# A change to a kernel

A Trainium2 kernel in raw Bass. Each change is traced through the code before it is run; then its result is given, and at the end why.

## The inputs

From the reference program:

~~~python
kernel_name = 'mk_xattn_ffn_d4_seqx_r8_8e31cc'
~~~

The reference program's inputs, by name, type and shape:

~~~text
x: float32 [32, 128, 128]
ctx_2048: float32 [32, 128, 256]
itok_Bx1_68_817: int32 [32, 1]
mask_BxS2_if0: int32 [32, 128]
mask_BxS2_ik0: int32 [32, 128]
mask_BxS2_fk1: float32 [32, 128]
L0_xattn_b: float32 [128]
L0_ffn_w1: float32 [8, 128, 512]
L0_ffn_w2: float32 [8, 512, 128]
L1_xattn_W_in: float32 [128, 128]
L1_xattn_b_in: float32 [128]
L1_xattn_g_res: float32 [128]
L1_xattn_g_init: float32 [256]
L1_ffn_attention_mask: float32 [4, 1, 512, 512]
L1_ffn_position_ids: int32 [4, 512]
L1_ffn_router_w: float32 [128, 1]
L1_ffn_router_b: float32 [1]
L1_ffn_wq: float32 [128, 128]
L1_ffn_wk: float32 [128, 128]
L1_ffn_wv: float32 [128, 128]
L1_ffn_wo: float32 [128, 128]
L1_ffn_w1: float32 [128, 512]
L1_ffn_w2: float32 [512, 128]
L1_ffn_ln1: float32 [128]
L1_ffn_ln2: float32 [128]
L2_xattn_b: float32 [1]
L2_ffn_w1: float32 [512, 128]
L2_ffn_conv_w: float32 [512, 1, 3]
L2_ffn_conv_b: float32 [512]
L2_ffn_w2: float32 [128, 512]
L3_xattn_W_src: float32 [256, 256]
L3_xattn_b_src: float32 [256]
L3_xattn_W_tgt: float32 [128, 128]
L3_xattn_b_tgt: float32 [128]
L3_xattn_W_out: float32 [128, 256]
L3_xattn_b_out: float32 [128]
L3_ffn_norm1_w: float32 [128]
L3_ffn_norm2_w: float32 [128]
L3_ffn_Wq: float32 [128, 128]
L3_ffn_Wdkv: float32 [64, 128]
L3_ffn_Wuk: float32 [128, 64]
L3_ffn_Wuv: float32 [128, 64]
L3_ffn_Wo: float32 [128, 128]
L3_ffn_ln_g: float32 [64]
L3_ffn_ln_b: float32 [64]
L3_ffn_gate_w: float32 [4, 128]
L3_ffn_gate_b: float32 [4]
L3_ffn_W1: float32 [4, 512, 128]
L3_ffn_b1: float32 [4, 512]
L3_ffn_W2: float32 [4, 128, 512]
L3_ffn_b2: float32 [4, 128]
~~~

## The kernel

This version passes the check below. Parts that the changes do not touch are left out, as marked.

~~~python
import itertools
from contextlib import ExitStack
import numpy as np
import concourse.bass as bass
from concourse import mybir
F32 = mybir.dt.float32
BF16 = mybir.dt.bfloat16
I32 = mybir.dt.int32
ALU = mybir.AluOpType
ACT = mybir.ActivationFunctionType
AX = mybir.AxisListType
B, S, D = 32, 128, 128
# ... lines 13 to 16 left out
COL_TILES = 8
LATENT = 64
TILES, PER_TILE, SLOTS = 4, 8, 16
KEPT = int(0.125 * S) - 1
RING = 4
# ... lines 22 to 29 left out
    last = max(lag for lag, _ in work)
# ... lines 31 to 38 left out
def wait_reuse(engine, signal, item, depth, per_item=1):
# ... lines 40 to 42 left out
    engine.wait_ge(semaphore, item * per_item + (begun - (depth - 1) * per_item))
class Link:
    def __init__(self, engine, signal, item, per_item):
        self.engine, self.per_item, self.n = engine, per_item, 0
        self.sem, begun = signal
# ... lines 48 to 71 left out
class Seq:
    def __init__(self, engine, signal, counts):
        self.engine, self.sem, self.counts = engine, signal, counts
# ... lines 75 to 77 left out
    def count(self, instruction):
        self.counts[self.sem] = self.counts.get(self.sem, 0) + 1
        instruction.then_inc(self.sem, 1)
    def end(self):
        self.engine.wait_ge(self.sem, self.counts[self.sem])
BIASES = ("L0", "L2", "L3")
def build(nc, t_in, out):
    with ExitStack() as ctx_:
        sems = {}
        def sem(name):
            if name not in sems:
                sems[name] = ctx_.enter_context(nc.semaphore(name))
            return sems[name]
        begun = {}
        def after(name, n=0):
            return sem(name), n + begun.get(name, 0)
# ... lines 94 to 99 left out
        ident = sb("ident", [128, 128])
# ... lines 101 to 112 left out
        ps = ctx_.enter_context(nc.psum_tensor("ps", [128, 8, 512], F32))
# ... lines 114 to 119 left out
        sel_bias = sb("sel_bias", [128, 128], BF16)
# ... lines 121 to 123 left out
        probs = sb("probs", [128, 2, 16 * 128])
        v_wide = sb("v_wide", [128, 2, COL_TILES * 82])
        pv_pick = sb("pv_pick", [128, 2, 72])
        pv = sb("pv", [128, 2, 256])
        row32 = sb("row32", [128, 2, 128])
        neg_max = sb("neg_max", [128, RING, 16])
# ... lines 130 to 132 left out
        o_sb = sb("o_sb", [128, 2, 128])
        oT = sb("oT", [128, 2, 128])
# ... lines 135 to 145 left out
        def v_tile(slot, heads, tile, i):
            at = tile * 82 + 32 * i if heads == 16 else tile * 32
            return v_wide[:, slot, at:at + 32]
        moments_taken = {}
        def moments_vector(dve, kind, stats=None, n=B, beside=None):
# ... lines 151 to 176 left out
            dve.sem_inc(sem("variance"), 1)
# ... lines 178 to 182 left out
        def table_for(act, function):
            act.wait_ge(sem("ones_set"), 1)
            at = moments_taken["table"] = moments_taken.get("table", -1) + 1
# ... lines 186 to 191 left out
        def norm(dst, b, k=None):
            return nc.vector.tensor_scalar(dst, x_all[:, b, :], mean_all[:, bass.ts(b, 1)], inv_all[:, bass.ts(b, 1)],
                                           ALU.subtract, ALU.mult)
        def measure(dve, updated, b, rows=x_all):
            dve.wait_ge(updated[0], updated[1] + b + 1)
            nc.vector.bn_stats(stats_all[:, b, :], rows[:, b, :]).then_inc(sem("measured"), 1)
        def parts_of(heads):
            dh = D // heads
            per = 32 // dh
            return dh, per, per * 128
        TURN_LAG = {True: 8, False: 6}
        def turned_max(post):
# ... lines 204 to 214 stand in the diff
            return 3 + (4 * b + (g + 2) % 4) % 3 if BANKS[L] == "ring" else 2 + g % 2
        def attention_counts(L, count, heads, post):
            once = ([] if post else ["q_row"]) + ["nm_split", "v_ready", "q_masked", "kT_ready", "nmT_ready", "weighted", "pv_ready",
                    "o_scaled", "x_updated", "nm_link", "o_link"]
# ... lines 219 to 226 stand in the diff
            if L in BIASES:
                counts["early_nmT"] = 2
            return counts
        def done(engine, name, item, count, each=1):
            if isinstance(item, int):
                if item < 0:
                    return
                item = min(item, count - 1)
            engine.wait_ge(*after(name, (item + 1) * each))
        def attention_vector(dve, L, count, heads, normalise, post):
            dh, per, N = parts_of(heads)
            H2 = heads // 2
            mask_at = 0 if heads == 16 else 4
            heads_mask = hmask[:, mask_at:mask_at + per].unsqueeze(2).broadcast_to([128, per, 128])
            if normalise:
# ... lines 242 to 247 stand in the diff
                        dve.wait_ge(*after("raw_scores", b * 4 + g + 1))
                        nc.vector.tensor_reduce(neg_max[:, k, per * g:per * g + per],
                                                ps[:, raw_bank(L, b, g), 0:N].rearrange("p (h k) -> p h k", h=per),
                                                AX.X, ALU.max, negate=True).then_inc(sem("max_taken"), 1)
                    return
                dve.wait_ge(*after("raw_scores", b * 2 + (u + 1)))
                nc.vector.tensor_reduce(neg_max[:, k, H2 * u:H2 * u + H2].rearrange("p (a h) -> p a h", a=2),
                                        ps[:, 4 * u:4 * u + 2, 0:N].rearrange("p a (h k) -> p a h k", h=per),
                                        AX.X, ALU.max, negate=True).then_inc(sem("max_taken"), 1)
            def take_qT(b, k):
                dve.wait_ge(*after("first_turned", b + 1))
                if not post:
                    if b < 2:
# ... lines 261 to 267 stand in the diff
            def take_kT(b, k):
                dve.wait_ge(*after("first_turned", b + 1))
                if normalise:
                    nc.vector.tensor_scalar(kT[:, k, :], ps[:, 6, 128:256],
                                            k_scale[:, 0 if L == "L0" else 1, bass.ts(b, 1)], None,
                                            ALU.mult).then_inc(sem("kT_ready"), 1)
                elif L == "L1":
                    nc.vector.tensor_scalar(kT[:, k, :], ps[:, 6, 128:256], 8 ** -0.5, None,
                                            ALU.mult).then_inc(sem("kT_ready"), 1)
                else:
                    nc.vector.tensor_copy(kT[:, k, :], ps[:, 6, 128:256]).then_inc(sem("kT_ready"), 1)
            def take_oT(b, k):
                dve.wait_ge(*after("first_turned", b + 7))
                nc.vector.tensor_copy(oT[:, k % 2, :], ps[:, 6, 256:384]).then_inc(sem("oT_ready"), 1)
            def take_o(b, k):
# ... lines 283 to 285 left out
                dve.wait_ge(*after("last_turned", b + 6))
# ... lines 287 to 294 left out
                nc.vector.tensor_tensor(o, got[:, :, 0:dh], inv_den[:, k % 2, 0:heads].unsqueeze(2).broadcast_to(
                    [128, heads, dh]), ALU.mult).then_inc(sem("o_scaled"), 1)
            def add_post(b, k):
                dve.wait_ge(*after("first_turned", b + 8))
                stream = {"L1": x1_tiles, "L3": x_all, "L4": z_all}[L]
                dst = stream[:, b, :]
                nc.vector.tensor_tensor(dst, dst, ps[:, 6, 384:512], ALU.add).then_inc(sem("x_updated"), 1)
                if count == B:
                    measure(dve, after("x_updated"), b, stream)
                else:
                    dve.wait_ge(*after("x_updated", b + 1))
                    nc.vector.bn_stats(stat[:, b, :], x1_tiles[:, b, :]).then_inc(sem("tile_measured"), 1)
            batches = iter(range(B))
            def pass_on():
                for b in itertools.islice(batches, 3):
                    nc.vector.scalar_tensor_tensor(x_all[:, b, :], q_all[:, b, :], keep[:, b:b + 1], x_all[:, b, :],
                                                   ALU.mult, ALU.add).then_inc(sem("ga_passed"), 1)
            def step(items):
                def at(lag, stage, *more):
# ... lines 314 to 324 stand in the diff
                if L == "L1":
                    pass_on()
                if not post:
                    at(7, lambda b, k: measure(dve, after("x_updated"), b))
            whole_steps(dve, count, 8 if post else 7, step)
        def attention_gpsimd(pool, L, count, heads, raw):
            dh, per, N = parts_of(heads)
            post = not raw
            def copy_rows(b, k):
                if L == "L0":
# ... lines 335 to 342 left out
            def split_max(b, k):
# ... lines 344 to 347 left out
                pool.wait_ge(*after("max_taken", (b + 1) * raw_jobs(L)))
                done(pool, max_turned(post), b - 2, count)
                link(nc.gpsimd.tensor_copy(spots[:, :, :, 0], nm))
                nc.gpsimd.tensor_tensor(spots[:, :, :, 1], nm, spots[:, :, :, 0], ALU.subtract
                                        ).then_inc(sem("nm_split"), 1)
                link.end()
            def copy_v(b, k):
                src = ctx_all[:, b, D:C] if raw else kv_all[:, b, D:C]
                done(pool, "weighted", b - 2, count)
                nc.gpsimd.tensor_copy(v_blocks(k % 2, heads)[:, :, 0:dh],
                                      src.rearrange("p (h d) -> p h d", h=heads)).then_inc(sem("v_ready"), 1)
            def add_o(b, k):
                pool.wait_ge(*after("o_scaled", b + 1))
                nc.gpsimd.tensor_tensor(x_all[:, b, :], x_all[:, b, :], o_sb[:, k % 2, :],
                                        ALU.add).then_inc(sem("x_updated"), 1)
            def cut(b, k, u):
                part = probs[:, k % 2, 8 * u * 128:8 * (u + 1) * 128].rearrange("p (h q) -> p h q", h=8)
                pool.wait_ge(*after("probs_ready", (b * 2 + (2 - u)) * (final_jobs(L) // 2)))
# ... lines 366 to 373 left out
            if L == "L4":
                work += [(4, lambda b, k: cut(b, k, 1))]
            steps(pool, count, work)
        def attention_scalar(act, L, count, heads, raw, post):
            dh, per, N = parts_of(heads)
            def norm_q(b, k):
                if isinstance(b, int) and b == 0:
                    act.wait_ge(sem("shift_ready"), 1 if L == "L0" else 2)
                done(act, "first_turned", b - 2, count)
                nc.scalar.activation(row32[:, k % 2, :], x_all[:, b, :], ACT.Identity, bias=shift_all[:, bass.ts(b, 1)],
# ... lines 384 to 392 stand in the diff
                nc.scalar.activation(nmT[:, slot, :], turned_max(post), ACT.Copy).then_inc(sem("early_nmT"), 1)
# ... lines 394 to 399 stand in the diff
                        nc.scalar.activation(probs[:, k % 2, N * g:N * (g + 1)], ps[:, final_bank(L, b, g), 0:N],
                                             ACT.Exp, bias=bias).then_inc(sem("probs_ready"), 1)
                    return
                act.wait_ge(*after("scores", b * 2 + (2 - u)))
                nc.scalar.activation(probs[:, k % 2, 2 * N * u:2 * N * (u + 1)].rearrange("p (a n) -> p a n", a=2),
                                     ps[:, 2:4, 0:N], ACT.Exp, bias=bias).then_inc(sem("probs_ready"), 1)
            def take_pv(b, k):
                act.wait_ge(*after("weighted", b + 1))
                done(act, "last_turned", b + (6 - 2 - 1), count + TURN_LAG[post] - 1)
                nc.scalar.activation(pv[:, k % 2, :], ps[:, 7, 0:256], ACT.Copy).then_inc(sem("pv_ready"), 1)
            def square(b, k):
                context_loaded(act, b)
                if b >= 8:
                    act.wait_ge(sem("squares"), b - 7)
                nc.scalar.activation(q_all[:, 16 + 2 * (b % 8):18 + 2 * (b % 8), :].rearrange("p a d -> p (a d)"),
                                     ctx_all[:, b, :], ACT.Square, accum_out=ctx_sq[:, b:b + 1]
                                     ).then_inc(sem("squares"), 1)
            def step(items):
# ... lines 418 to 430 stand in the diff
            table_for(act, ACT.Exp)
            whole_steps(act, count, 5, step)
        def attention_tensor(pe, L, count, heads, mask_parts, mask, post_w):
            dh, per, N = parts_of(heads)
            post = post_w is not None
            raw = not post
            def query_rows(b, k):
                return row32[:, k % 2, :] if raw else qk_tiles[:, b, 0:128] if L == "L1" else q_all[:, b, :]
            def key_rows(b):
                return ctx_all[:, b, 0:D] if raw else qk_tiles[:, b, 128:256] if L == "L1" else kv_all[:, b, 0:D]
            cut_later = L == "L4"
            four = [128, per, 128]
            def raw_free(b, g):
                if raw_jobs(L) == 4:
                    if 4 * b + g >= 3:
                        pe.wait_ge(*after("max_taken", 4 * b + g - 2))
                elif b and g % 2 == 0:
                    pe.wait_ge(*after("max_taken", (b - 1) * 2 + g // 2 + 1))
            def final_free(b, g):
                if final_jobs(L) == 4:
                    job, held = 4 * b + (g + 2) % 4, 3 if BANKS[L] == "ring" else 2
                    if job >= held:
                        pe.wait_ge(*after("probs_ready", job - held + 1))
                elif g == 0:
                    pe.wait_ge(*after("probs_ready", b * 2 + 1))
                elif g == 2:
                    done(pe, "probs_ready", b - 1, count, 2)
            def rows_of(g):
# ... lines 459 to 486 stand in the diff
                        nc.tensor.matmul(dst, kT[rows_of(g), k, :], qTm[rows_of(g), k, 0:N],
# ... lines 488 to 513 stand in the diff
                    raw_free(b, a)
                    for part in range(mask_parts):
                        for j in range(4):
                            nc.tensor.matmul(ps[32 * j:32 * j + 32, raw_bank(L, b, a), 0:N], identb[:, 32 * j:32 * j + 32],
                                             mask(k, part).unsqueeze(1).broadcast_to(four), start=part == 0, stop=False,
                                             skip_group_check=True)
            def mask_whole(b, k):
                for a in range(2):
                    raw_free(b, 2 + a)
                    for part in range(mask_parts):
                        nc.tensor.matmul(ps[:, raw_bank(L, b, 2 + a), 0:N], identb[:], mask(k, part).unsqueeze(1).broadcast_to(four),
                                         start=part == 0, stop=False, skip_group_check=True)
            G, W, deep = heads // 2, heads // 2 * (dh + 1), heads // COL_TILES
            def turns(items):
                def item(lag):
                    return items[lag] if lag in items else None
                ahead = next(iter(items.items()))
                at_one = ahead[1][0] + ahead[0] - 1
                def max_read():
                    done(pe, "nmT_ready", at_one - 3, count)
                    if L in BIASES and at_one in (1, 2):
                        pe.wait_ge(*after("early_nmT", at_one))
                early = L in BIASES and at_one < 2
                def turn_max(last):
                    if not (item(3) or early):
                        return last
                    if L in BIASES and item(1):
                        done(pe, "bias_set", item(1)[0], count)
                    if item(3):
# ... lines 543 to 590 stand in the diff
                if post:
                    done(pe, "nmT_ready", b + 2, count)
                done(pe, "o_scaled", b - 1, count)
# ... lines 594 to 600 stand in the diff
                            last = nc.tensor.matmul(ps[32 * j:32 * j + 32, 7, 128 * half:128 * half + 128],
                                                    v_tile(k % 2, heads, 4 * half + j, i),
                                                    probs[:, k % 2, 128 * h:128 * h + 128], start=i == 0,
# ... lines 604 to 611 stand in the diff
                    mask_whole(*items[2])
                if 2 in items or 4 in items:
                    halves(items.get(2), items.get(4), 1)
                if 5 in items:
                    weighted(*items[5])
                if mask_parts and 1 in items:
                    mask_strips(*items[1])
                if L == "L0" and min(items) >= 3:
                    sum_products(pe, min(items) - 3)
            whole_steps(pe, count, TURN_LAG[post], step)
# ... lines 622 to 699 left out
        def turn_rows(pe):
            def stage(b, k):
                pe.wait_ge(*after("normed", b + 1))
                wait_reuse(pe, after("rowT"), b, 2)
                nc.tensor.transpose(ps[:, k % 2, 0:128], row32[:, k % 2, :], ident[:]).then_inc(sem("turned"), 1)
            return stage
        def turn_x(pe):
            def stage(b, k):
                wait_reuse(pe, after("rowT"), b, 2)
                nc.tensor.transpose(ps[:, k % 2, 0:128], x_all[:, b, :], ident[:]).then_inc(sem("turned"), 1)
# ... lines 710 to 717 left out
        def bias_spot(c, n=1):
            bank, at = ((0, 0), (0, 128), (0, 256), (0, 384), (1, 0), (1, 128), (1, 256), (1, 384), (2, 384))[c]
            return ps[0:3, bank, at:at + 128 * n]
        def sum_products(pe, part):
            if part == 0:
                pe.wait_ge(sem("l0_weights"), 32)
                pe.wait_ge(*after("max_taken", raw_jobs("L0") * B))
# ... lines 725 to 749 left out
        def ffn0_tensor(pe):
            def multiply(b, k):
                pe.wait_ge(*after("rowT", b + 1))
                wait_reuse(pe, after("added"), b, RING)
# ... lines 754 to 827 left out
        def depool_tensor(pe):
# ... lines 829 to 833 left out
            def counts(b, k):
# ... lines 835 to 843 left out
            def total(b, k):
# ... lines 845 to 848 left out
                dst = ps[:, 2 + k % 2, 0:128]
# ... lines 850 to 853 left out
            def turn(b, k):
                pe.wait_ge(*after("normed", b + 1))
                wait_reuse(pe, after("rowT"), b, 1)
                nc.tensor.transpose(ps[:, 0, 0:128], row32[:, k % 2, :], ident[:]).then_inc(sem("turned"), 1)
            steps(pe, B, [(0, ends), (2, counts), (4, matrix), (4, turn), (5, total)])
        xd_all = q_all
        def route_vector(dve):
# ... lines 861 to 879 left out
            dve.sem_inc(sem("ga_angles"), 1)
            def weigh(b, k):
                dve.wait_ge(sem("rt_normed"), b + 1)
                wait_reuse(dve, (sem("rt_weighed"), 0), b, RING)
# ... lines 884 to 888 left out
            dve.sem_inc(sem("rt_wcol"), 1)
            wT, left, top, code = (route_row[:, 128 * i:128 * i + 128] for i in range(4))
            first, second = route_top[:, 0:8], route_top[:, 8:16]
# ... lines 892 to 903 left out
            dve.sem_inc(sem("rt_coded"), 1)
# ... lines 905 to 914 left out
        def route_tensor(pe):
            pe.wait_ge(sem("rt_wcol"), 1)
            nc.tensor.matmul(ps[0:B, 4, 0:128], wcol[:], ident[:], start=True, stop=True).then_inc(sem("rt_wT"), 1)
# ... lines 918 to 1037 left out
        def expand_tensor(pe):
            for o in range(2):
                for T in range(TILES):
                    pairs = pick_pair[:, o, 4 * T:4 * T + 4, :].rearrange("p h n -> p (h n)")
# ... lines 1042 to 1152 left out
        def bit_tensor(pe):
            def hidden(b, k):
                pe.wait_ge(*after("rowT", b + 1))
                wait_reuse(pe, after("bt_silu"), b, 2)
                dst = ps[:, 2 + k % 2, :]
# ... lines 1158 to 1200 left out
        def cross_tensor(pe):
# ... lines 1202 to 1207 left out
            def queries(b, k):
                pe.wait_ge(*after("rowT", b + 1))
                wait_reuse(pe, after("cr_q"), b, 2)
                dst = ps[:, 4 + k % 2, 0:256]
                nc.tensor.matmul(dst, onesb[0:3, :], bias_rows[:, 384:640], start=True, stop=False)
                nc.tensor.matmul(dst, rowT[:, k % 2, :], w_tgt[:], start=False, stop=True).then_inc(sem("used"), 1)
            def keys(b, k):
                pe.wait_ge(sem("cr_ctxT"), b + 1)
                wait_reuse(pe, after("cr_kv_taken"), b, 2)
                dst = ps[:, 6 + k % 2, 0:256]
# ... lines 1218 to 1227 left out
        def latent_vector(dve):
# ... lines 1229 to 1232 left out
            def query(b, k):
# ... lines 1234 to 1236 left out
                half = turned_halves[:, k, :]
# ... lines 1238 to 1263 left out
            def key(b, k):
                dve.wait_ge(sem("la_kv"), b + 1)
                wait_reuse(dve, after("la_k"), b, RING)
                half, src = turned_halves[:, k, :], ps[:, 6 + k % 2, :]
# ... lines 1268 to 1272 left out
        def latent_gpsimd(pool):
            pads_gpsimd(pool, 16)
            def query(b, k):
                pool.wait_ge(sem("la_halves"), b + 1)
                half = turned_halves[:, k, :]
                nc.gpsimd.tensor_tensor(q_all[:, b, :], half[:, 0:128], half[:, 128:256],
                                        ALU.add).then_inc(sem("la_q"), 1)
            def key(b, k):
                pool.wait_ge(sem("la_key_halves"), b + 1)
                half = turned_halves[:, k, :]
# ... lines 1283 to 1286 left out
        def latent_scalar(act):
# ... lines 1288 to 1301 left out
            def scale(b, k):
                wait_reuse(act, after("la_latent_turned"), b, 2)
                nc.scalar.activation(o_sb[:, k % 2, 0:LATENT], lat_raw[:, b, :], ACT.Identity,
                                     bias=lat_shift[:, b:b + 1], scale=lat_scale[:, b:b + 1]
                                     ).then_inc(sem("la_latent"), 1)
            def take_turned(b, k):
                act.wait_ge(sem("la_latent_turned"), b + 1)
                wait_reuse(act, after("la_kv"), b, 2)
                nc.scalar.activation(oT[0:LATENT, k % 2, :], ps[0:LATENT, 4 + k % 2, 0:128], ACT.Identity,
                                     bias=col("ln_b", LATENT), scale=col("ln_g", LATENT)).then_inc(sem("la_latentT"), 1)
# ... lines 1312 to 1360 left out
        def expert_vector(dve):
# ... lines 1362 to 1393 left out
            def combine(i, k, link, e):
# ... lines 1395 to 1397 left out
                dst = total if e == 0 else term
# ... lines 1399 to 1436 left out
        def expert_scalar(act):
            def group(i, k):
                for c in range(0, CHUNKS, 2):
# ... lines 1440 to 1442 left out
                    nc.scalar.activation(hid[:, c % 4, :], ps[:, c % 2, :], ACT.Relu,
                                         bias=b1_col[:, c:c + 1]).then_inc(sem("mo_relu_even"), 1)
# ... lines 1445 to 1521 left out
        bias, valid, any_valid = small[:, 0:B], small[:, B:2 * B], small[:, 96:128]
# ... lines 1523 to 1582 left out
        def context_loaded(engine, b):
            n = B // CTX_PARTS
            if b % n == 0:
                engine.wait_ge(sem("ctx_loaded_%d" % (b // n)), 16)
# ... lines 1587 to 1649 left out
        def route_aside(pool):
            q = Seq(pool, sem("aside_seq"), moments_taken)
            V = nc.gpsimd
            bias, valid = small[:, 128:160], small[:, 160:192]
# ... lines 1654 to 1699 left out
        phases = [
            dict(sync=prep_sync, scalar=prep_scalar, gpsimd=prep_gpsimd, vector=prep_vector),
            dict(vector=lambda e: attention_vector(e, "L0", B, 16, True, False),
                 counts=attention_counts("L0", B, 16, False),
                 gpsimd=lambda e: attention_gpsimd(e, "L0", B, 16, True),
                 scalar=lambda e: attention_scalar(e, "L0", B, 16, True, False),
                 tensor=lambda e: attention_tensor(e, "L0", B, 16, 0, None, None), sync=late_loads),
            dict(vector=ffn0_vector, scalar=ffn0_scalar, tensor=ffn0_tensor, gpsimd=ffn0_aside,
                 counts={n: B for n in ("turned", "rowT", "used", "added")}),
            dict(vector=depool_vector, scalar=depool_scalar, tensor=depool_tensor, gpsimd=depool_gpsimd,
                 counts=row_counts(added=1, link2=2, link3=1)),
            dict(vector=route_vector, scalar=route_scalar, tensor=route_tensor, gpsimd=route_aside),
            dict(vector=gather_vector, scalar=gather_scalar, tensor=gather_tensor),
            dict(vector=lambda e: attention_vector(e, "L1", TILES, 16, False, True),
                 counts=attention_counts("L1", TILES, 16, True),
                 gpsimd=lambda e: attention_gpsimd(e, "L1", TILES, 16, False),
                 scalar=lambda e: attention_scalar(e, "L1", TILES, 16, False, True),
                 tensor=lambda e: attention_tensor(e, "L1", TILES, 16, 3, tile_mask, w_o1[:])),
            dict(vector=expand_vector, scalar=expand_scalar, tensor=expand_tensor, gpsimd=expand_aside),
            dict(vector=lambda e: attention_vector(e, "L2", B, 8, True, False),
                 counts=attention_counts("L2", B, 8, False),
                 gpsimd=lambda e: attention_gpsimd(e, "L2", B, 8, True),
                 scalar=lambda e: attention_scalar(e, "L2", B, 8, True, False),
                 tensor=lambda e: attention_tensor(e, "L2", B, 8, 0, None, None)),
            dict(vector=bit_vector, scalar=bit_scalar, tensor=bit_tensor,
                 counts=row_counts(added=1, link=6, link2=5)),
            dict(vector=cross_vector, scalar=cross_scalar, tensor=cross_tensor,
                 counts=row_counts(added=1)),
            dict(vector=lambda e: attention_vector(e, "L3", B, 8, False, True),
                 counts=attention_counts("L3", B, 8, True),
                 gpsimd=lambda e: attention_gpsimd(e, "L3", B, 8, False),
                 scalar=lambda e: attention_scalar(e, "L3", B, 8, False, True),
                 tensor=lambda e: attention_tensor(e, "L3", B, 8, 0, None, w_out2[:])),
# ... lines 1733 to 1739 left out
                 tensor=lambda e: attention_tensor(e, "L4", B, 16, 1, causal_mask, w_o3[:]),
# ... lines 1741 to 1748 left out
        for at, kind, beside in ((1, "ln", None), (2, "ln", None), (3, "ln_rms", "ctx"), (4, "ln", None),
                                 (8, "ln", None), (9, "ln", None), (10, "ln", None), (12, "ln_rms6", "ln"),
                                 (14, "rms", None)):
# ... lines 1752 to 1793 left out
    row = t % 32
    sel_rows = np.stack([row // 2 == i for i in range(4)] + [(row >= 8) & (row < 11)], 1)
    hmask = np.stack([row // 8 == i for i in range(4)] + [row // 16 == i for i in range(2)], 1)
    pv_pick = np.zeros((128, 2, 72))
# ... lines 1798 to 1822 left out
    get = {k: np.asarray(v) for k, v in inputs.items()}
# ... lines 1824 to 1855 left out
~~~

## The check

Each version is built for the chip and then run in the instruction-level simulator with its race detector on. The run must end, and the outputs must be finite and agree with the reference within bounds. A version can fail by a data race, a semaphore race, a deadlock, NaN or inf, wrong values, a read of memory that it has not written, or a refusal by the build. The simulator fills memory that was never written with NaN and refuses most reads of bytes that still belong to an earlier tile.

## Change 1, to the kernel above

~~~diff
--- before.py
+++ after.py
@@ -204,11 +204,23 @@
             return bank_b[7][:, 800:928] if post else bank_b[6][:, 512:640]
         def max_turned(post):
             return "last_turned" if post else "first_turned"
-        BANKS = {'L0': 'ring', 'L1': 'pairs', 'L2': 'pairs', 'L3': 'pairs', 'L4': 'ring'}
+        BANKS = {'L0': 'ring', 'L1': 'pairs', 'L2': 'items', 'L3': 'items', 'L4': 'pairs'}
         def raw_jobs(L):
-            return 4 if BANKS[L] == "ring" else 2
+            return {"ring": 4, "pairs": 2, "banks": 2, "items": 1}[BANKS[L]]
         def final_jobs(L):
-            return 2 if BANKS[L] == "pairs" else 4
+            return {"ring": 4, "pairs": 2, "banks": 4, "items": 1}[BANKS[L]]
+        def raw_pair(b):
+            return (2 * b + 1) % 3
+        def final_pair(b):
+            return 2 * b % 3
+        def raw_at(L, b, g, heads_width):
+            if BANKS[L] == "items":
+                return 2 * raw_pair(b) + g // 2, heads_width * (g % 2)
+            return raw_bank(L, b, g), 0
+        def final_at(L, b, g, heads_width):
+            if BANKS[L] == "items":
+                return 2 * final_pair(b) + g // 2, heads_width * (g % 2)
+            return final_bank(L, b, g), 0
         def raw_bank(L, b, g):
             return (4 * b + g) % 3 if BANKS[L] == "ring" else 4 * (g // 2) + g % 2
         def final_bank(L, b, g):
@@ -219,8 +231,8 @@
             once += ["oT_ready"] if post else []
             once += ["bias_set"] if L in BIASES else []
             counts = {n: count for n in once}
-            counts.update({n: raw_jobs(L) * count for n in ("max_taken", "raw_scores")})
-            counts.update({n: final_jobs(L) * count for n in ("scores", "probs_ready")})
+            counts.update({"max_taken": raw_jobs(L) * count, "raw_scores": max(raw_jobs(L), 2) * count})
+            counts.update({"scores": max(final_jobs(L), 2) * count, "probs_ready": final_jobs(L) * count})
             if L == "L4":
                 counts["probs_masked"] = 2 * count
             counts.update({n: count + TURN_LAG[post] - 1 for n in ("first_turned", "last_turned")})
@@ -242,6 +254,15 @@
                 nc.vector.scalar_tensor_tensor(shift_all[:], mean_all[:], -1.0, inv_all[:, 0:B], ALU.mult,
                                                ALU.mult).then_inc(sem("shift_ready"), 1)
             def take_max(b, k, u):
+                if raw_jobs(L) == 1:
+                    if u:
+                        dve.wait_ge(*after("raw_scores", b * 2 + 2))
+                        done(dve, "nm_split", b - RING, count)
+                        pair = 2 * raw_pair(b)
+                        nc.vector.tensor_reduce(neg_max[:, k, 0:heads].rearrange("p (a h) -> p a h", a=2),
+                                                ps[:, pair:pair + 2, 0:2 * N].rearrange("p a (h k) -> p a h k", h=2 * per),
+                                                AX.X, ALU.max, negate=True).then_inc(sem("max_taken"), 1)
+                    return
                 done(dve, "nm_split", b - RING, count)
                 if raw_jobs(L) == 4:
                     for g in (2 * u, 2 * u + 1):
@@ -261,7 +282,7 @@
                         dve.wait_ge(*after("early_nmT", b + 1))
                     else:
                         done(dve, "nmT_ready", b - 2, count)
-                done(dve, "scores", b - RING, count, final_jobs(L))
+                done(dve, "scores", b - RING, count, max(final_jobs(L), 2))
                 nc.vector.tensor_tensor(qTm[:, k, 0:N].rearrange("p (i q) -> p i q", i=per),
                                         ps[:, 6, 0:128].unsqueeze(1).broadcast_to([128, per, 128]),
                                         heads_mask, ALU.mult).then_inc(sem("q_masked"), 1)
@@ -314,11 +335,13 @@
                     if lag in items:
                         stage(*items[lag], *more)
                 at(2, take_max, 0)
-                at(6, take_o)
+                if not post:
+                    at(6, take_o)
                 at(1, take_qT)
                 at(1, take_kT)
                 if post:
                     at(7, take_oT)
+                    at(6, take_o)
                 if post:
                     at(8, add_post)
                 at(2, take_max, 1)
@@ -384,9 +407,9 @@
                                      scale=inv_all[:, bass.ts(b, 1)]).then_inc(sem("q_row"), 1)
             def take_nmT(b, k):
                 act.wait_ge(*after(max_turned(post), b + 3))
-                done(act, "scores", b - RING, count, final_jobs(L))
+                done(act, "scores", b - RING, count, max(final_jobs(L), 2))
                 if L in BIASES:
-                    done(act, "raw_scores", b - 2, count, raw_jobs(L))
+                    done(act, "raw_scores", b - 2, count, max(raw_jobs(L), 2))
                 nc.scalar.activation(nmT[:, k, :], turned_max(post), ACT.Copy).then_inc(sem("nmT_ready"), 1)
             def take_first_biases(t, slot):
                 act.wait_ge(*after(max_turned(post), t))
@@ -394,6 +417,12 @@
             def exps(b, k, u):
                 done(act, "weighted", b - 2, count)
                 bias = bias_col[:, BIASES.index(L), bass.ts(b, 1)] if L in BIASES else 0.0
+                if final_jobs(L) == 1:
+                    act.wait_ge(*after("scores", b * 2 + 2))
+                    pair = 2 * final_pair(b)
+                    nc.scalar.activation(probs[:, k % 2, 0:4 * N].rearrange("p (a n) -> p a n", a=2),
+                                         ps[:, pair:pair + 2, 0:2 * N], ACT.Exp, bias=bias).then_inc(sem("probs_ready"), 1)
+                    return
                 if final_jobs(L) == 4:
                     for g in (2 * u, 2 * u + 1):
                         act.wait_ge(*after("scores", b * 4 + (g + 2) % 4 + 1))
@@ -418,13 +447,14 @@
                 def at(lag, stage, *more):
                     if lag in items:
                         stage(*items[lag], *more)
-                at(4, exps, 1)
+                at(5 if final_jobs(L) == 1 else 4, exps, 1)
                 if L in BIASES and 1 in items and isinstance(items[1][0], int) and items[1][0] < 2:
                     take_first_biases(items[1][0] + 1, (items[1][0] - 2) % RING)
                 at(3, take_nmT)
                 if raw:
                     at(0, norm_q)
-                at(4, exps, 0)
+                if final_jobs(L) > 1:
+                    at(4, exps, 0)
                 at(5, take_pv)
                 if L == "L0":
                     at(0, square)
@@ -459,28 +489,23 @@
                 return slice(32 * g, 32 * g + 32)
             def halves(r_item, s_item, u):
                 v = 1 - u
-                r_groups = (2 * u, 2 * u + 1) if r_item is not None else ()
-                s_groups = (2 * v, 2 * v + 1) if s_item is not None else ()
-                if r_item is not None:
-                    b, k = r_item
-                    if u == 0:
-                        done(pe, "q_masked", b, count)
-                        done(pe, "kT_ready", b, count)
-                        if L in BIASES:
-                            if isinstance(b, int) and b < 2:
-                                pe.wait_ge(*after("early_nmT", b + 1))
-                            else:
-                                done(pe, "nmT_ready", b - 2, count)
-                    for g in r_groups:
-                        raw_free(b, g)
+                whole = BANKS[L] == "items"
+                r_groups = () if r_item is None else (u, 2 + u) if whole else (2 * u, 2 * u + 1)
+                s_groups = () if s_item is None else (v, 2 + v) if whole else (2 * v, 2 * v + 1)
                 if s_item is not None:
                     b, k = s_item
-                    if u == 0:
+                    if u == (1 if whole else 0):
                         done(pe, "nmT_ready", b, count)
                     masked_scores = mask_parts and not cut_later
+                    if whole and u == 0:
+                        pe.wait_ge(*after("scores", b * 2 + 1))
                     for g in s_groups:
-                        final_free(b, g)
-                        dst = ps[:, final_bank(L, b, g), 0:N]
+                        if whole and g == 0:
+                            done(pe, "max_taken", b + 1, count)
+                        elif not whole:
+                            final_free(b, g)
+                        bank, at = final_at(L, b, g, N)
+                        dst = ps[:, bank, at:at + N]
                         for part in range(mask_parts if masked_scores else 0):
                             nc.tensor.matmul(dst, mask(k, part), identb[:].unsqueeze(1).broadcast_to(four),
                                              start=part == 0, stop=False, skip_group_check=True)
@@ -488,26 +513,43 @@
                                          start=not masked_scores, stop=False, skip_group_check=True)
                 if r_item is not None:
                     b, k = r_item
+                    if u == 0:
+                        done(pe, "q_masked", b, count)
+                        done(pe, "kT_ready", b, count)
+                        if L in BIASES:
+                            if b < 2:
+                                pe.wait_ge(*after("early_nmT", b + 1))
+                            else:
+                                done(pe, "nmT_ready", b - 2, count)
+                        if whole and b >= 4:
+                            pe.wait_ge(*after("probs_ready", b - 3))
+                    elif whole:
+                        pe.wait_ge(*after("raw_scores", b * 2 + 1))
+                    for g in () if whole else r_groups:
+                        raw_free(b, g)
                     if L in BIASES:
                         for g in r_groups:
-                            nc.tensor.matmul(ps[:, raw_bank(L, b, g), 0:N], sel_bias[rows_of(g), :],
+                            bank, at = raw_at(L, b, g, N)
+                            nc.tensor.matmul(ps[:, bank, at:at + N], sel_bias[rows_of(g), :],
                                              nmT[rows_of(g), (k + 2) % RING, :].unsqueeze(1).broadcast_to([32, per, 128]),
                                              start=True, stop=False, skip_group_check=True)
                     for i in range(per):
                         for g in r_groups:
-                            dst = ps[:, raw_bank(L, b, g), 128 * i:128 * i + 128]
+                            bank, at = raw_at(L, b, g, N)
+                            dst = ps[:, bank, at + 128 * i:at + 128 * i + 128]
                             last = nc.tensor.matmul(dst, qTm[rows_of(g), k, 128 * i:128 * i + 128], kT[rows_of(g), k, :],
                                                     start=False, stop=True, skip_group_check=True)
-                            if i == per - 1 and (raw_jobs(L) == 4 or g % 2):
+                            if i == per - 1 and (raw_jobs(L) == 4 or g == r_groups[1]):
                                 last.then_inc(sem("raw_scores"), 1)
                 if s_item is not None:
                     b, k = s_item
                     for i in range(per):
                         for g in s_groups:
-                            dst = ps[:, final_bank(L, b, g), 128 * i:128 * i + 128]
+                            bank, at = final_at(L, b, g, N)
+                            dst = ps[:, bank, at + 128 * i:at + 128 * i + 128]
                             last = nc.tensor.matmul(dst, sel_max[rows_of(g), i, :], nmT[rows_of(g), k, :], start=False,
                                                     stop=True, skip_group_check=True)
-                            if i == per - 1 and (final_jobs(L) == 4 or g % 2):
+                            if i == per - 1 and (final_jobs(L) == 4 or g == s_groups[1]):
                                 last.then_inc(sem("scores"), 1)
             def mask_strips(b, k):
                 for a in range(2):
@@ -543,48 +585,59 @@
                         done(pe, "nm_split", item(3)[0], count)
                     slot = item(3)[1] if item(3) else (at_one - 2) % RING
                     return nc.tensor.transpose(turned_max(post), nm3[:, slot, :], identb[:])
-                max_read()
-                done(pe, "o_scaled", at_one - 6, count)
-                done(pe, "pv_ready", at_one - 5, count)
-                last = turn_max(None) if post else None
-                if item(6):
-                    b, k = item(6)
-                    for half in range(2):
-                        last = nc.tensor.matmul(ps[:, 7, 256 + W * half:256 + W * half + W],
-                                                pv[:, k % 2, 128 * half:128 * half + 128],
-                                                pv_pick[:, 0 if heads == 16 else 1, 0:W], start=True, stop=True)
-                if last is None:
-                    pe.sem_inc(sem("last_turned"), 1)
+                def first_part():
+                    done(pe, "q_masked", at_one - 1, count)
+                    done(pe, "kT_ready", at_one - 1, count)
+                    if post:
+                        done(pe, "oT_ready", at_one - 7, count)
+                        done(pe, "x_updated", at_one - 8, count)
+                    else:
+                        max_read()
+                    last = None
+                    if post and item(8):
+                        b, k = item(8)
+                        done(pe, "oT_ready", b, count)
+                        last = nc.tensor.matmul(ps[:, 6, 384:512], oT[:, k % 2, :], post_w, start=True, stop=True)
+                    if post and item(7):
+                        b, k = item(7)
+                        done(pe, "o_scaled", b, count)
+                        last = nc.tensor.transpose(ps[:, 6, 256:384], o_sb[:, k % 2, :], ident[:])
+                    if item(1):
+                        b, k = item(1)
+                        if L == "L0":
+                            context_loaded(pe, b)
+                        if raw:
+                            done(pe, "q_row", b, count)
+                        nc.tensor.transpose(ps[:, 6, 0:128], query_rows(b, k), ident[:])
+                        last = nc.tensor.transpose(ps[:, 6, 128:256], key_rows(b), ident[:])
+                    if raw:
+                        last = turn_max(last)
+                    if last is None:
+                        pe.sem_inc(sem("first_turned"), 1)
+                    else:
+                        last.then_inc(sem("first_turned"), 1)
+                def last_part():
+                    if post:
+                        max_read()
+                    done(pe, "o_scaled", at_one - 6, count)
+                    done(pe, "pv_ready", at_one - 5, count)
+                    last = turn_max(None) if post else None
+                    if item(6):
+                        b, k = item(6)
+                        for half in range(2):
+                            last = nc.tensor.matmul(ps[:, 7, 256 + W * half:256 + W * half + W],
+                                                    pv[:, k % 2, 128 * half:128 * half + 128],
+                                                    pv_pick[:, 0 if heads == 16 else 1, 0:W], start=True, stop=True)
+                    if last is None:
+                        pe.sem_inc(sem("last_turned"), 1)
+                    else:
+                        last.then_inc(sem("last_turned"), 1)
+                if post:
+                    first_part()
+                    last_part()
                 else:
-                    last.then_inc(sem("last_turned"), 1)
-                done(pe, "q_masked", at_one - 1, count)
-                done(pe, "kT_ready", at_one - 1, count)
-                if post:
-                    done(pe, "oT_ready", at_one - 7, count)
-                    done(pe, "x_updated", at_one - 8, count)
-                last = None
-                if post and item(8):
-                    b, k = item(8)
-                    done(pe, "oT_ready", b, count)
-                    last = nc.tensor.matmul(ps[:, 6, 384:512], oT[:, k % 2, :], post_w, start=True, stop=True)
-                if post and item(7):
-                    b, k = item(7)
-                    done(pe, "o_scaled", b, count)
-                    last = nc.tensor.transpose(ps[:, 6, 256:384], o_sb[:, k % 2, :], ident[:])
-                if item(1):
-                    b, k = item(1)
-                    if L == "L0":
-                        context_loaded(pe, b)
-                    if raw:
-                        done(pe, "q_row", b, count)
-                    nc.tensor.transpose(ps[:, 6, 0:128], query_rows(b, k), ident[:])
-                    last = nc.tensor.transpose(ps[:, 6, 128:256], key_rows(b), ident[:])
-                if raw:
-                    last = turn_max(last)
-                if last is None:
-                    pe.sem_inc(sem("first_turned"), 1)
-                else:
-                    last.then_inc(sem("first_turned"), 1)
+                    last_part()
+                    first_part()
             def weighted(b, k):
                 done(pe, "v_ready", b, count)
                 done(pe, "pv_ready", b - 1, count)
@@ -594,7 +647,10 @@
                 ready = "probs_masked" if cut_later else "probs_ready"
                 for half in (1, 0):
                     each = 1 if cut_later else final_jobs(L) // 2
-                    pe.wait_ge(*after(ready, (b * 2 + (2 - half)) * each))
+                    if each:
+                        pe.wait_ge(*after(ready, (b * 2 + (2 - half)) * each))
+                    elif half:
+                        pe.wait_ge(*after(ready, b + 1))
                     for i in range(deep):
                         for j in range(4):
                             h = half * G + deep * j + i
@@ -604,8 +660,9 @@
                                                     stop=i == deep - 1)
                 last.then_inc(sem("weighted"), 1)
             def step(items):
-                if 2 in items or 4 in items:
-                    halves(items.get(2), items.get(4), 0)
+                second = 5 if BANKS[L] == "items" else 4
+                if 2 in items or second in items:
+                    halves(items.get(2), items.get(second), 0)
                 if any(lag in items for lag in range(1, TURN_LAG[post] + 1)):
                     turns({lag: it for lag, it in items.items() if lag})
                 if mask_parts and 2 in items:
~~~

### Trace

1. Diff, hunk by hunk.
- BANKS: L2 and L3 go "pairs" to "items", L4 "ring" to "pairs". New `raw_pair`, `final_pair`, `raw_at`, `final_at` address PSUM banks 0-5.
- Counts: `raw_scores` and `scores` at least 2 per item; `max_taken` and `probs_ready` 1 per item for "items".
- `take_max`: one reduce over a bank pair at u=1. `take_qT`: scores multiple becomes `max(final_jobs(L), 2)`.
- DVE step: for post, `take_o` moves behind `take_oT`.
- `take_nmT`: multiples. `exps`: one Exp over a pair at lag 5.
- `halves`: s work ahead of r waits, groups (u, 2+u), new waits.
- `turns`: split into `first_part` and `last_part`; raw runs first_part first.
- `weighted`: `each` may be 0. PE step: `second` is 5 for "items".

2. Shapes for "items". L2 and L3 have 8 heads, so dh=16, per=2, N=256. Two groups at offsets 0 and 256 fill 512 fp32, exactly one 2 KiB bank. Head g*2+i sits in bank g//2 at 256*(g%2)+128*i. The reduce views `"p a (h k) -> p a h k", h=2 * per`, giving 2x4 heads into `neg_max[:, k, 0:8]`, index 4a+2(g%2)+i = 2g+i, matching. The Exp writes 4N=1024 columns in the same order, and `weighted` reads `128 * h`. The layout agrees.

3. Which half runs when? The second `halves` call keeps `items.get(4)` with u=1, giving s_groups (0,2). The first uses lag 5 with u=0, giving (1,3). So final(b) has its first half at step b+4 and its second at step b+5. `u == (1 if whole else 0)` places the nmT wait on the first half, and the g==0 test for max_taken also falls there, first in the loop. At t=35 lag 4 is item 31; at t=36 lag 5 is item 31. Each half increments `scores` once, since `g == s_groups[1]`; 2 per item, as counted. Raw: u=0 (0,2), u=1 (1,3), likewise 2.

4. Do pairs overlap? Raw/final pairs: b=0: 1/0; b=1: 0/2; b=2: 2/1; b=3: 1/0. Raw(b) is written at step b+2.
- Pair 0: raw(1) step 3, final(0) steps 4-5, raw(4) step 6, final(3) step 7. Final(0) waits max_taken for item 1 through `done(pe, "max_taken", b + 1, count)`. Raw(4) waits `probs_ready` >= 1, Exp(0) finished.
- Pair 1: raw(0) step 2, raw(3) step 5, final(2) step 6. Raw(3) skips `b >= 4`; is max(0) over? Final(0) at step 4 has already made PE wait for max_taken >= 2. Closed.
- Pair 2: raw(2) step 4, final(1) step 5 (max_taken >= 3), raw(5) step 7 (probs_ready >= 2).
- End: raw(31) and final(30) share pair 0; final(31) takes pair 2 and its max wait is clamped to 32, the whole count.

5. Could one start clear another's bits? The Trainium skill's PSUM page says a first matmul clears the entire bank's bits on its quadrants, leaving data. Each half finishes its accumulation within one `halves` call, and its partner's start comes later. Between the QK start and the sel_max add, only r starts intervene: at u=0 raw(b) is in 2b+1 and final(b-3) in 2b; at u=1 final(b-2) is in 2b+2. All different modulo 3, so the bits stand.

6. Row tiles: that page also forbids two row tiles writing one bank at once. Groups 0 and 2, or 1 and 3, use different banks. Across halves the waits `"raw_scores", b * 2 + 1` and `"scores", b * 2 + 1` demand the earlier half's last matmul; TensorE's page states matmuls complete in program order. Only PE increments either, so no foreign increment can meet these waits.

7. Buffer reuse. qTm and nmT have four slots and final(b) now reads until step b+5. `take_qT(b+4)` waits scores >= 2(b+1), and `take_kT` follows that wait on the DVE queue. `take_nmT(b+4)` waits the same, plus raw_scores of b+2, the bias reader of nmT(b). probs: Exp(b) waits weighted(b-2).

8. Deadlock for "items", raw L2, step t. PE u=0 needs its own scores, q_masked(t-2), nmT_ready(t-4), probs_ready through item t-6: all from step t-1 of the others. first_part needs nmT_ready(t-4), q_row(t-1), again earlier work, and nm_split(t-3), from Pool's step t, where split_max waits only for max_taken(t-3) of DVE step t-1 and a first_turned of an earlier step. last_part needs o_scaled(t-7), pv_ready(t-6). u=1 needs nmT_ready(t-4), max_taken(t-3), from DVE step t-1. `weighted(t-5)` needs probs_ready t-4: ACT's step t begins with Exp(t-5), waiting scores 2(t-5)+2, given at PE u=0. take_nmT then waits first_turned t. DVE take_o waits last_turned t, then take_qT waits nmT_ready(t-3), which ACT gives without DVE. No cycle. First trips: step 1 early_nmT 1 precedes take_qT(0), then raw(0) at step 2.

9. Does raw's swapped turning lose protection? Bank 6 is read by DVE (q_masked, kT_ready, waited on at t-2) and ACT (max). `max_read()` moved into first_part for raw, ahead of the transposes. The waits left in last_part, o_scaled and pv_ready, guard bank 7, which only last_part and weighted write. Post keeps the old order, max_read first. Nothing is uncovered.

10. Post DVE order: take_oT(t-7) needs first_turned t, whose first_part needs o_scaled(t-7), oT_ready(t-8), x_updated(t-9), all from DVE step t-1. Moving take_o(t-6) later delays only weighted(t-5), after both turns. Safe. Lines 283-294 of take_o are partly unseen.

11. L4 as "pairs": N=512, raw banks 0,1,4,5, final 2,3. mask_strips(b) waits max_taken 2(b-1)+1, mask_whole 2(b-1)+2, both before their start writes. Final u=0 waits probs_ready 2b, u=1 waits 2b+1, supplied by Exp(b,1) from u=0's scores. `cut` waits (2b+2-u)*1. Consistent.

12. `halves` reorder for ring L0: the s part at u=1 needs probs_ready 4b+1 at most, from Exp on the u=0 scores; it never needs r of the same call. r's waits still precede its writes. `if b < 2` drops the isinstance test; other printed lines such as `if job >= held` already compare b plainly. `weighted`: each=0 gives one wait on b+1 at half 1, covering both halves.

13. Phase entry: raw(0) now opens banks 2,3 at step 2 where finals used them at step 4. L3 reads q_all with no wait of its own, so phases must be separated; the separating lines are left out.

14. Weighing: no fault was found. The riskiest new access is final(b) over raw(b+1)'s pair, closed by `done(pe, "max_taken", b + 1, count)` on the first half. Remaining doubt lies in phase boundaries and unseen lines. The forecast is a pass.

Verdict before the run: it passes the check (chance of passing: 86 in 100).

### Result

The version passed the check. It also gave the right result on a Trainium2 chip.

## Why change 1 passed

A near version failed with a data race:

~~~text
PsumBankConflict: PSUM bank conflict (core 0): PE WRITE(ps) and the earlier PE WRITE(ps) both use PSUM bank 2, partitions 0-31, and nothing orders them: the earlier instruction is PE instruction #2848 and engine PE is only synchronized with PE instructions through #2843. PSUM collision: two Tensor Engine matmuls from different row tiles (stationary operands at SBUF partitions 0 and 32, tiling mode 32x128) write the same PSUM bank quadrant (partitions 0-127 and 0-127) without ordering. The PE array runs different row tiles of one tiling mode concurrently; on trn2 this is NRT error 1004 (PSUM_COLLISION) at 4 or more fp32 columns per matmul and silently wrong sums at 1-2 columns.
[cut]
~~~

From that version to this one (the hunks that bear on the fault; 5 others are left out):

~~~diff
--- before.py
+++ after.py
@@ -498,4 +498,6 @@
                         done(pe, "nmT_ready", b, count)
                     masked_scores = mask_parts and not cut_later
+                    if whole and u == 0:
+                        pe.wait_ge(*after("scores", b * 2 + 1))
                     for g in s_groups:
                         if whole and g == 0:
@@ -522,4 +524,6 @@
                         if whole and b >= 4:
                             pe.wait_ge(*after("probs_ready", b - 3))
+                    elif whole:
+                        pe.wait_ge(*after("raw_scores", b * 2 + 1))
                     for g in () if whole else r_groups:
                         raw_free(b, g)
@@ -536,5 +540,5 @@
                             last = nc.tensor.matmul(dst, qTm[rows_of(g), k, 128 * i:128 * i + 128], kT[rows_of(g), k, :],
                                                     start=False, stop=True, skip_group_check=True)
-                            if i == per - 1 and (raw_jobs(L) == 4 or g == r_groups[1] and (u or not whole)):
+                            if i == per - 1 and (raw_jobs(L) == 4 or g == r_groups[1]):
                                 last.then_inc(sem("raw_scores"), 1)
                 if s_item is not None:
@@ -546,5 +550,5 @@
                             last = nc.tensor.matmul(dst, sel_max[rows_of(g), i, :], nmT[rows_of(g), k, :], start=False,
                                                     stop=True, skip_group_check=True)
-                            if i == per - 1 and (final_jobs(L) == 4 or g == s_groups[1] and (v or not whole)):
+                            if i == per - 1 and (final_jobs(L) == 4 or g == s_groups[1]):
                                 last.then_inc(sem("scores"), 1)
             def mask_strips(b, k):
~~~

In an "items" item, N = 256, so groups 0 and 1 share one bank and groups 2 and 3 the other. Their stationary operands, `rows_of(g)`, start at partitions 0, 32, 64 and 96. The rule, stated by the PSUM page of the Trainium skill and by the message, is that two row tiles may not write one bank quadrant at once.

The kernel holds because each half takes one group per bank (0 and 2, then 1 and 3) and the second half is fenced: `pe.wait_ge(*after("raw_scores", b * 2 + 1))` for raw, `pe.wait_ge(*after("scores", b * 2 + 1))` for final. The first half's last matmul now increments, so the fence has something to wait for; matmuls complete in program order, so its partner in the other bank is covered too.

The near version incremented only in the second half (`(u or not whole)`, `(v or not whole)`) and had no fence. Its message names PE #2848, bank 2, stationary partitions 0 and 32: row tiles 0 and 1. Bank 2 belongs to pair 1, which raw(0) opens first, so the pair is likely groups 0 and 1 of a raw item; the message does not name the matmuls. The later PSUM bits and reads rest on the pair rotation, which stays clear.

The trace in hindsight. The forecast was right. Step 6 decided it: it named the row-tile rule, split groups 0/2 and 1/3 across banks, and closed the cross-half order with the two waits that the near version lacks. Step 4's pair rotation (raw 1, 0, 2; final 0, 2, 1) and its wait values recount correctly. Steps 1 and 9 are false on the turning order: under `else`, raw keeps the old order, `last_part()` and then `first_part()`, while post is the one swapped, with `first_part()` ahead of `max_read()` and the rest of `last_part()`. Each part carries the waits for the bank it writes, so the verdict does not change. Step 14 ranked the `max_taken` wait as riskiest, while the near version broke on the fence of step 6. Steps 10 and 13 rested partly on left-out lines: the rest of `take_o` and the separation of phases. The passing run with the race detector settles those doubts for this program, and the chip run gave the right result.

To carry over. When a change packs groups with stationary operands at different row-tile partitions into one PSUM bank, check that every pair of different row tiles in one tiling mode that writes the same bank quadrant is separated by a wait on PE itself or an explicit drain, and, where that wait is between two halves of one item as here, that the increment it waits for is on the earlier group's last matmul, on a later matmul before the wait, or from an engine that waited for one of these, rather than only at the end of the item.
